# A change to a kernel

A Trainium2 kernel in Tile for eight cores. Each change is traced through the code before it is run; then its result is given, and at the end why.

## The inputs

From the reference program:

~~~python
kernel_name = 'mk_prb_d1_jaxref_r8_c470a9'
~~~

The reference program's inputs, by name, type and shape, before any split over the cores:

~~~text
L0_attn_x: bfloat16 [16, 512, 128]
L0_attn_Wq: bfloat16 [128, 1024]
L0_attn_Wk: bfloat16 [128, 1024]
L0_attn_Wv: bfloat16 [128, 1024]
L0_attn_Wo: bfloat16 [1024, 128]
L0_attn_bo: bfloat16 [128]
L0_attn_rel_pos_bias: bfloat16 [16, 128]
L0_ffn_wqkv: bfloat16 [2, 128, 1536]
L0_ffn_q_scale: bfloat16 [2, 64]
L0_ffn_k_scale: bfloat16 [2, 64]
L0_ffn_wo: bfloat16 [2, 512, 128]
L0_ffn_ln_g: bfloat16 [2, 128]
L0_ffn_ln_b: bfloat16 [2, 128]
L0_ffn_w1: bfloat16 [2, 128, 682]
L0_ffn_b1: bfloat16 [2, 682]
L0_ffn_w2: bfloat16 [2, 341, 128]
L0_ffn_b2: bfloat16 [2, 128]
~~~

## The kernel

This version passes the check below.

~~~python
import numpy as np
import ml_dtypes
from concourse import mybir
import concourse.bass as bass
from concourse.libnrt import PhysicalAddress, get_dma_mask_from_physical, logical_to_physical_core_id
A = mybir.AluOpType
AF = mybir.ActivationFunctionType
BF = mybir.dt.bfloat16
F32 = mybir.dt.float32
NEG = -1e30
RLO, RHI = 1e-30, 1e20
def input_shard_spec():
    return {"L0_attn_x": (("core_a", "core_b", "hbm"), None, None)}
def _consts():
    c = {}
    c["ident"] = np.eye(128)
    c["center"] = np.eye(128) - 1.0 / 128
    c["mean"] = np.full((128, 128), 1.0 / 128)
    r = np.arange(128)[:, None] - 64
    q = np.arange(64)[None, :]
    ok = (r <= q) & (q <= r + 64)
    m = np.where(ok, 0.0, NEG)
    m0 = np.where(ok & (r >= 0), 0.0, NEG)
    c["mask"] = np.concatenate([m0] + [m] * 7, axis=1)
    sel = np.zeros((128, 4, 128))
    for j in range(4):
        for p in range(128):
            for o in range(128):
                if o // 8 == j * 4 + p // 32:
                    sel[p, j, o] = 1.0
    c["sel"] = sel.reshape(128, 512)
    n, dh = 512, 64
    half_idx = np.arange(0, dh, 2, dtype=np.float32)
    inv_freq = (1.0 / 10000.0 ** (half_idx / dh)).astype(np.float32)
    t = np.arange(n, dtype=np.float32)
    fr = t[:, None] * inv_freq[None, :]
    base = (half_idx + 0.4 * dh) / (1.4 * dh)
    power = (t - n // 2) / 32.0
    sc = base[None, :] ** power[:, None]
    cos, sin = np.cos(fr), np.sin(fr)
    for nm, a in (("cq", cos * sc), ("sq", sin * sc), ("ck", cos / sc), ("sk", sin / sc)):
        c[nm] = np.tile(a.T, (4, 1))
    offs, parts, o = {}, [], 0
    for k, v in c.items():
        offs[k] = (o, v.shape[1])
        parts.append(v)
        o += v.shape[1]
    return offs, np.concatenate(parts, axis=1).astype(ml_dtypes.bfloat16)
def _maskq():
    qq = np.arange(64)[:, None]
    r = np.arange(128)[None, :] - 64
    ok = (r <= qq) & (qq <= r + 64)
    m = np.where(ok, 0.0, NEG)
    m0 = np.where(ok & (r >= 0), 0.0, NEG)
    top = np.concatenate([m0, m, m, m], axis=1)
    bot = np.concatenate([m, m, m, m], axis=1)
    return np.concatenate([top, bot], axis=0).astype(ml_dtypes.bfloat16)
def kernel(tc, ins, outs):
    nc = tc.nc
    out = outs[0]
    x = ins["L0_attn_x"]
    offs, cnp = _consts()
    cdram = nc.inline_tensor(cnp, name="kconst")
    mqdram = nc.inline_tensor(_maskq(), name="kmaskq")
    NC = cnp.shape[1]
    SMALL = offs["cq"][0]
    from contextlib import ExitStack
    with ExitStack() as es:
        cp = es.enter_context(tc.sbuf_pool(name="const", bufs=1))
        wp = es.enter_context(tc.sbuf_pool(name="work", bufs=2))
        pA = es.enter_context(tc.psum_pool(name="psA", bufs=4))
        pF = es.enter_context(tc.psum_pool(name="psF", bufs=2))
        cur = [0]
        def atile(shape=(128, 512), dt=F32):
            return pA.tile([*shape], dt, name="a", tag="a")
        def ftile(shape=(128, 512), dt=F32):
            return pF.tile([*shape], dt, name=f"f{cur[0]}", tag=f"f{cur[0]}")
        def nosync(frm, to):
            tc.add_manual_dep(frm, to.name, mybir.DependencyInfo(mybir.DependencyClass.NoSync, mybir.DependencyReason.DATA), reason="table order")
        def act(*a, **k):
            i = nc.scalar.activation(*a, **k)
            ins = getattr(i, "ins", i)
            return ins
        pes = ExitStack()
        pp = pes.enter_context(tc.sbuf_pool(name="pro", bufs=1))
        nc.scalar.preload_act_table_set("natural_log_exp_and_others")
        xt = pp.tile([128, 8, 128], BF, name="xt")
        nc.sync.dma_start(out=xt[:].rearrange("p (b m) c -> p b m c", b=2), in_=x[:, :, :].rearrange("b (p m) c -> p b m c", m=4))
        cs = cp.tile([128, SMALL], BF, name="cs")
        ct = pp.tile([128, NC - SMALL], BF, name="ct")
        nc.scalar.dma_start(out=cs[:, :SMALL], in_=cdram[:, :SMALL])
        def C(k):
            o, n = offs[k]
            return cs[:, o:o + n] if o < SMALL else ct[:, o - SMALL:o - SMALL + n]
        zt = cp.tile([128, 128], BF, name="zt")
        nc.vector.memset(zt[:], 0.0)
        wup = atile()
        for _ in range(9):
            nc.tensor.matmul(wup[:].rearrange("p (k f) -> p k f", k=4), zt[:], zt[:].unsqueeze(1).to_broadcast([128, 4, 128]), start=True, stop=True)
        wraw = []
        wvf = []
        for l in range(2):
            wraw.append(pp.tile([128, 1024], BF, name=f"wraw{l}"))
            wvf.append(cp.tile([128, 512], BF, name=f"wvf{l}"))
        wq = cp.tile([128, 1024], BF, name="wq")
        wk = cp.tile([128, 1024], BF, name="wk")
        wv = cp.tile([128, 1024], BF, name="wv")
        nc.sync.dma_start(out=wraw[0][:], in_=ins["L0_ffn_wqkv"][0, :, 0:1024])
        nc.scalar.dma_start(out=wv[:], in_=ins["L0_attn_Wv"][:, :])
        nc.sync.dma_start(out=wvf[0][:], in_=ins["L0_ffn_wqkv"][0, :, 1024:1536])
        nc.scalar.dma_start(out=wq[:], in_=ins["L0_attn_Wq"][:, :])
        nc.sync.dma_start(out=wk[:], in_=ins["L0_attn_Wk"][:, :])
        nc.sync.dma_start(out=ct[:], in_=cdram[:, SMALL:])
        rows = pp.tile([32, 128], BF, name="rows")
        nc.vector.memset(rows[:], 0.0)
        relb = cp.tile([16, 128], BF, name="relb")
        for ti, nm in enumerate(("L0_ffn_q_scale", "L0_ffn_k_scale")):
            src = ins[nm][:, :].rearrange("l (f d) -> (l f) d", f=2).unsqueeze(1).to_broadcast([4, 4, 32])
            nc.sync.dma_start(out=rows[ti * 4:ti * 4 + 4, :].rearrange("r (h d) -> r h d", h=4), in_=src)
        nc.sync.dma_start(out=rows[8:10, :], in_=ins["L0_ffn_ln_g"][:, :])
        nc.sync.dma_start(out=rows[10:12, :], in_=ins["L0_ffn_ln_b"][:, :])
        nc.sync.dma_start(out=rows[12:14, :], in_=ins["L0_ffn_b2"][:, :])
        b1v = ins["L0_ffn_b1"][:, :].rearrange("l (a j) -> (l a) j", a=2)
        for k, n in enumerate((128, 128, 85)):
            nc.sync.dma_start(out=rows[14 + k * 4:18 + k * 4, 0:n], in_=b1v[:, k * 128:k * 128 + n])
        nc.sync.dma_start(out=relb[:], in_=ins["L0_attn_rel_pos_bias"][:, :])
        nc.sync.dma_start(out=wraw[1][:], in_=ins["L0_ffn_wqkv"][1, :, 0:1024])
        nc.sync.dma_start(out=wvf[1][:], in_=ins["L0_ffn_wqkv"][1, :, 1024:1536])
        w1a = pp.tile([128, 2, 682], BF, name="w1a")
        nc.sync.dma_start(out=w1a[:], in_=ins["L0_ffn_w1"][:, :, :].rearrange("l p c -> p l c"))
        w1s = [w1a[:, 0], w1a[:, 1]]
        wo2, w2s = [], []
        for l in range(2):
            t = cp.tile([128, 4, 128], BF, name=f"wo2{l}")
            nc.sync.dma_start(out=t[:], in_=ins["L0_ffn_wo"][l, :, :].rearrange("(k p) c -> p k c", p=128))
            wo2.append(t)
            t = cp.tile([128, 3, 128], BF, name=f"w2{l}")
            nc.sync.dma_start(out=t[:, 0:2, :], in_=ins["L0_ffn_w2"][l, 0:256, :].rearrange("(k p) c -> p k c", p=128))
            nc.sync.dma_start(out=t[:85, 2, :], in_=ins["L0_ffn_w2"][l, 256:341, :])
            w2s.append(t)
        wo = cp.tile([128, 8, 128], BF, name="wo")
        nc.sync.dma_start(out=wo[:], in_=ins["L0_attn_Wo"][:, :].rearrange("(k p) c -> p k c", p=128))
        bob = cp.tile([128, 2, 128], BF, name="bob")
        nc.sync.dma_start(out=bob[:, 0, :], in_=ins["L0_attn_bo"][:].partition_broadcast(128))
        nc.sync.dma_start(out=bob[:, 1, :], in_=ins["L0_ffn_b2"][1, :].partition_broadcast(128))
        GW = [512, 512]
        gath = [nc.dram_tensor(f"gath{b}", [8, 128, GW[b]], BF) for b in range(2)]
        xcopy = nc.dram_tensor("xcopy", [128, 1024], BF)
        gx = nc.dram_tensor("gx", [8, 128, 1024], BF)
        def zero_gath(b, after):
            flat = gath[b][:, :, :].flatten()
            i = nc.sync.dma_start(out=flat[0:524288].rearrange("(q k f) -> q k f", q=128, f=128), in_=zt[:].unsqueeze(1).to_broadcast([128, 32, 128]))
            nosync(getattr(i, "ins", i), getattr(after, "ins", after))
        ident = C("ident")
        eps5 = cp.tile([128, 1], F32, name="eps5")
        nc.vector.memset(eps5[:], 1e-5)
        eps30 = cp.tile([128, 1], F32, name="eps30")
        nc.vector.memset(eps30[:], 1e-30)
        st = cp.tile([128, 8, 6], F32, name="st")
        mv = cp.tile([128, 8, 2], F32, name="mv")
        lv = cp.tile([128, 8], F32, name="lv")
        rs = cp.tile([128, 8], F32, name="rs")
        xn = pp.tile([128, 8, 128], BF, name="xn")
        xnT = cp.tile([128, 1024], BF, name="xnT")
        hT0 = cp.tile([128, 2, 512], BF, name="hT")
        nc.gpsimd.memset(hT0[64:128, :, 0:1], 0.0)
        def input_norm(b):
            ts = range(b * 4, b * 4 + 4)
            for t in ts:
                nc.vector.bn_stats(out=st[:, t, :], in_=xt[:, t, :])
            for t in ts:
                nc.vector.bn_aggr(out=mv[:, t, :], in_=st[:, t, :])
            act(lv[:, b * 4:b * 4 + 4], mv[:, b * 4:b * 4 + 4, 1], AF.Ln, bias=eps5[:, 0:1])
            act(rs[:, b * 4:b * 4 + 4], lv[:, b * 4:b * 4 + 4], AF.Exp, scale=-0.5)
            for t in ts:
                nc.vector.tensor_scalar(out=xn[:, t, :], in0=xt[:, t, :], scalar1=mv[:, t, 0:1], scalar2=rs[:, t:t + 1],
                                        op0=A.subtract, op1=A.mult)
            xnp = ftile([128, 512], BF)
            for t in ts:
                nc.tensor.transpose(xnp[:, (t - b * 4) * 128:(t - b * 4 + 1) * 128], xn[:, t, :], ident)
            nc.vector.tensor_copy(xnT[:, b * 512:(b + 1) * 512].rearrange("c (p m) -> c p m", m=4), xnp[:].rearrange("c (m p) -> c p m", m=4))
            shift_into(hT0, xnT, b, nc.vector)
        def shift_into(dst, src, b, eng):
            eng.tensor_copy(dst[0:64, b, :], src[0:64, b * 512:(b + 1) * 512])
            eng.tensor_copy(dst[64:128, b, 1:512], src[64:128, b * 512:b * 512 + 511])
        HB = [(0, 128), (128, 128), (256, 85)]
        wqk = []
        tabs = []
        w1p = []
        b1p = []
        for l in range(2):
            wqk.append(cp.tile([128, 2, 2, 2, 128], BF, name=f"wqk{l}"))
            tabs.append(cp.tile([128, 2, 2, 2, 512], BF, name=f"tab{l}"))
        def permute_qk(l):
            for ty in range(2):
                for g in range(2):
                    nc.gpsimd.tensor_copy(
                        wqk[l][:, ty, g].rearrange("p f (h d) -> p f h d", h=4),
                        wraw[l][:, ty * 512 + g * 256:ty * 512 + g * 256 + 256].rearrange("p (h f d) -> p f h d", h=4, f=2))
        def tables(l, eng):
            tt = tabs[l]
            for ty, (cn, sn) in enumerate((("cq", "sq"), ("ck", "sk"))):
                ia, ib = ty * 4 + l * 2, ty * 4 + l * 2 + 1
                for k, nm, v, c in ((0, cn, cv, ia), (0, cn, cv, ib), (1, sn, ncv, ib), (1, sn, cv, ia)):
                    half = 1 if (k == 0) == (c == ib) else 0
                    eng.tensor_scalar(out=tt[:, ty, k, half, :], in0=C(nm), scalar1=v[:, c:c + 1], scalar2=None, op0=A.mult)
        permute_qk(0)
        input_norm(0)
        input_norm(1)
        KP = [cp.tile([128, 2, 2, 576], BF, name=f"KP{b}") for b in range(2)]
        QP = [cp.tile([128, 2, 2, 512], BF, name=f"QP{b}") for b in range(2)]
        VO = [cp.tile([128, 4, 8, 65], BF, name=f"VO{b}") for b in range(2)]
        VE = [cp.tile([128, 4, 8, 65], BF, name=f"VE{b}") for b in range(2)]
        VA = cp.tile([128, 8, 16, 65], BF, name="VA")
        for b in range(2):
            nc.gpsimd.memset(KP[b][:, :, :, 0:64], 0.0)
            nc.gpsimd.memset(VO[b][:, :, :, 64:65], 1.0)
            nc.gpsimd.memset(VE[b][0:64, 0, :, :], 0.0)
        nc.gpsimd.memset(VA[:, :, :, 64:65], 1.0)
        gT2 = cp.tile([128, 3, 2, 512], BF, name="gT")
        rcs = cp.tile([128, 64, 4], F32, name="rcs")
        guard = [False]
        def normalize(o, dst, k):
            rc = rcs[:, k, :].unsqueeze(2)
            nc.vector.reciprocal(rc, o[:, :, 64:65])
            nc.vector.tensor_tensor(out=dst, in0=o[:, :, 0:64], in1=rc.to_broadcast([128, 4, 64]), op=A.mult)
        rnd = {}
        def ffn_qkv(l, b):
            h = hT0[:, b, :]
            XS = {}
            SQS = {}
            for ty in range(2):
                for g in range(2):
                    X = wp.tile([128, 2, 512], BF, name="X", bufs=8)
                    SQ = wp.tile([128, 2, 512], BF, name="SQ", bufs=3)
                    XS[ty, g] = X
                    SQS[ty, g] = SQ
                    for f in range(2):
                        p = ftile()
                        nc.tensor.matmul(p[:], wqk[l][:, ty, g, f, :], h, start=True, stop=True)
                        if f and l == 0 and b == 0:
                            nc.vector.tensor_copy(X[:, f, :], p[:])
                        else:
                            act(X[:, f, :], p[:], AF.Copy)
                    nc.vector.tensor_tensor(out=SQ[:], in0=X[:], in1=X[:], op=A.mult)
                    yield
            pn = ftile()[:]
            i = 0
            for ty in range(2):
                for g in range(2):
                    for f in range(2):
                        nc.tensor.matmul(pn, C("sel")[:, (ty * 2 + g) * 128:(ty * 2 + g + 1) * 128], SQS[ty, g][:, f, :],
                                         start=(i == 0), stop=(i == 7))
                        i += 1
            yield
            act(pn, pn, AF.Ln, bias=eps30[:, 0:1])
            rn = wp.tile([128, 512], BF, name="rn", bufs=2)
            act(rn[:], pn, AF.Exp, scale=-0.5)
            nc.vector.tensor_scalar(out=rn[:], in0=rn[:], scalar1=1e12, scalar2=None, op0=A.min)
            RN = wp.tile([128, 4, 512], BF, name="RN", bufs=1)
            for j in range(4):
                rnd[l, b] = nc.sync.dma_start(out=RN[:, j, :], in_=rn[j * 32:j * 32 + 32:8, :].unsqueeze(1).to_broadcast([4, 32, 512]))
            for m in range(4):
                p = ftile()
                nc.tensor.matmul(p[:], h[:, m * 128:(m + 1) * 128], wvf[l][:], start=True, stop=True)
                act(VO[b][:, m, :, 0:64], p[:].rearrange("p (h d) -> p h d", h=8), AF.Copy)
                yield
            nc.sync.dma_start(out=VE[b][64:128, :], in_=VO[b][0:64, :])
            nc.sync.dma_start(out=VE[b][0:64, 1:4], in_=VO[b][64:128, 0:3])
            for g in range(2):
                for ty in range(2):
                    Xv = XS[ty, g][:]
                    XH = XS[ty, g]
                    eng = nc.gpsimd if g else nc.vector
                    nc.vector.tensor_tensor(out=XH[:], in0=Xv, in1=RN[:, ty * 2 + g:ty * 2 + g + 1, :].to_broadcast([128, 2, 512]), op=A.mult)
                    m1 = wp.tile([128, 2, 512], BF, name="m1", bufs=1)
                    m2 = wp.tile([128, 2, 512], BF, name=f"m2{g}", bufs=1)
                    nc.vector.tensor_tensor(out=m1[:], in0=XH[:], in1=tabs[l][:, ty, 0], op=A.mult)
                    eng.tensor_tensor(out=m2[:], in0=XH[:, ::-1, :], in1=tabs[l][:, ty, 1], op=A.mult)
                    dst = QP[b][:, g] if ty == 0 else KP[b][:, g, :, 64:576]
                    nc.vector.tensor_tensor(out=dst, in0=m1[:], in1=m2[:], op=A.add)
        def ffn_attn(l, b):
            O = wp.tile([128, 4, 512], BF, name="Of", bufs=2)
            Pj = {}
            def sim(g, hp):
                S = [ftile(), ftile()]
                for h in range(2):
                    nc.tensor.matmul(S[h][:], ident, C("mask"), start=True, stop=False)
                for w in range(8):
                    for f in range(2):
                        for hh in range(2):
                            h = hp * 2 + hh
                            nc.tensor.matmul(S[hh][:, w * 64:w * 64 + 64],
                                             KP[b][32 * h:32 * h + 32, g, f, w * 64:w * 64 + 128],
                                             QP[b][32 * h:32 * h + 32, g, f, w * 64:w * 64 + 64],
                                             start=False, stop=(f == 1 and w == 7), tile_position=(32 * h, 0))
                for hh in range(2):
                    P = wp.tile([128, 512], BF, name=f"Pf{b}", bufs=2)
                    act(P[:], S[hh][:], AF.Exp, scale=8.0)
                    Pj[g, hp, hh] = P
            def sim_max(g, hp):
                for hh in range(2):
                    h = hp * 2 + hh
                    S = ftile([128, 4, 128])
                    nc.tensor.matmul(S[:], ident, maskq, start=True, stop=False)
                    for w in range(8):
                        for f in range(2):
                            nc.tensor.matmul(S[(w % 2) * 64:(w % 2) * 64 + 64, w // 2, :],
                                             QP[b][32 * h:32 * h + 32, g, f, w * 64:w * 64 + 64],
                                             KP[b][32 * h:32 * h + 32, g, f, w * 64:w * 64 + 128],
                                             start=False, stop=(f == 1 and w >= 6), tile_position=(32 * h, (w % 2) * 64))
                    mx = wp.tile([128, 4, 1], F32, name="mx", bufs=2)
                    nc.vector.tensor_reduce(out=mx[:, :, 0], in_=S[:], op=A.max, axis=mybir.AxisListType.X)
                    nc.vector.tensor_tensor(out=S[:], in0=S[:], in1=mx[:].to_broadcast([128, 4, 128]), op=A.subtract)
                    E = wp.tile([128, 2, 512], BF, name="SQ", bufs=3)
                    act(E[:, 0, :], S[:].rearrange("p m k -> p (m k)"), AF.Exp, scale=8.0)
                    tp = ftile([128, 512], BF)
                    for m in range(4):
                        nc.tensor.transpose(tp[:, m * 128:(m + 1) * 128], E[:, 0, m * 128:(m + 1) * 128], ident)
                    P = wp.tile([128, 512], BF, name=f"Pf{b}", bufs=2)
                    nc.vector.tensor_copy(P[:], tp[:])
                    Pj[g, hp, hh] = P
            def pv(g, hp):
                for hh in range(2):
                    P = Pj.pop((g, hp, hh))
                    o_ = ftile()
                    nc.tensor.matmul(o_[:], ident, C("mask"), start=True, stop=True)
                    o = o_[:, 0:260].rearrange("p (m d) -> p m d", m=4)
                    hd = g * 4 + hp * 2 + hh
                    for w in range(8):
                        V = VE[b] if w % 2 == 0 else VO[b]
                        nc.tensor.matmul(o[(w % 2) * 64:(w % 2) * 64 + 64, w // 2, :], P[:, w * 64:w * 64 + 64],
                                         V[:, w // 2, hd, :], start=True, stop=True)
                    normalize(o, O[:, :, hd * 64:hd * 64 + 64], 32 + l * 16 + b * 8 + hd)
            js = [(g, hp) for g in range(2) for hp in range(2)]
            for j in js:
                (sim_max if guard[0] else sim)(*j)
                yield
                pv(*j)
                yield
            yield from ffn_o(l, b, O)
        def ffn_o(l, b, O):
            OT = O
            tps = [ftile([128, 2, 512], BF), ftile([128, 2, 512], BF)]
            for k in range(4):
                for m in range(4):
                    nc.tensor.transpose(tps[k // 2][:, k % 2, m * 128:(m + 1) * 128], O[:, m, k * 128:(k + 1) * 128], ident)
            nc.vector.tensor_copy(OT[:, 0:2, :], tps[0][:])
            act(OT[:, 2:4, :], tps[1][:], AF.Copy)
            yield
            y = ftile()[:]
            for k in range(4):
                nc.tensor.matmul(y, wo2[l][:, k, :], OT[:, k, :], start=(k == 0), stop=(k == 3))
            res = xnT if l == 0 else x2T[0]
            nc.vector.tensor_tensor(out=x1[:, b * 512:(b + 1) * 512], in0=y, in1=res[:, b * 512:(b + 1) * 512], op=A.add)
            shift_into(h20, x1, b, nc.vector)
            yield
        h20 = cp.tile([128, 2, 512], BF, name="h2")
        nc.gpsimd.memset(h20[64:128, :, 0:1], 0.0)
        hns = cp.tile([128, 2, 512], BF, name="hns")
        def ffn_ln(l, b):
            hc, va = ftile()[:], ftile()[:]
            nc.tensor.matmul(hc, C("center"), h20[:, b, :], start=True, stop=True)
            sq = wp.tile([128, 512], BF, name="lsq", bufs=1)
            act(sq[:], hc, AF.Square)
            nc.tensor.matmul(va, C("mean"), sq[:], start=True, stop=True)
            act(va, va, AF.Ln, bias=eps5[:, 0:1])
            rstd = wp.tile([128, 512], BF, name="rstd", bufs=1)
            act(rstd[:], va, AF.Exp, scale=-0.5)
            nc.vector.tensor_tensor(out=hns[:, b, :], in0=hc, in1=rstd[:], op=A.mult)
            yield
        def ffn_mlp(l, b):
            gp = None
            for k, (o, n) in enumerate(HB):
                pg = ftile()
                nc.tensor.matmul(pg[:n, :], w1p[l][:, 341 + o:341 + o + n], hns[:, b, :], start=True, stop=True)
                gi = act(gT2[:n, k, b, :], pg[:n, :], AF.Gelu, bias=b1p[l][:n, 3 + k:4 + k])
                if gp is not None:
                    nosync(gi, gp)
                gp = gi
            t = nc.scalar.preload_act_table_set("natural_log_exp_and_others")
            t = getattr(t, "ins", t)
            nosync(t, gi)
            yield
            for k, (o, n) in enumerate(HB):
                pa = ftile()
                nc.tensor.matmul(pa[:n, :], w1p[l][:, o:o + n], hns[:, b, :], start=True, stop=True)
                nc.vector.scalar_tensor_tensor(out=gT2[:n, k, b, :], in0=pa[:n, :], scalar=b1p[l][:n, k:k + 1], in1=gT2[:n, k, b, :],
                                               op0=A.add, op1=A.mult)
            yield
            if l == 0:
                y = ftile()[:]
                for k, (o, n) in enumerate(HB):
                    nc.tensor.matmul(y, w2s[l][:n, k, :], gT2[:n, k, b, :], start=(k == 0), stop=(k == 2))
                nc.vector.scalar_tensor_tensor(out=x2T[0][:, b * 512:(b + 1) * 512], in0=y, scalar=b2f[:, l:l + 1],
                                               in1=x1[:, b * 512:(b + 1) * 512], op0=A.add, op1=A.add)
                shift_into(hT0, x2T[0], b, nc.vector)
                yield
        def attn_v(t):
            for hf in range(2):
                p = atile()
                nc.tensor.matmul(p[:], xnT[:, t * 128:(t + 1) * 128], wv[:, hf * 512:(hf + 1) * 512], start=True, stop=True)
                act(VA[:, t, hf * 8:hf * 8 + 8, 0:64], p[:].rearrange("p (h d) -> p h d", h=8), AF.Copy)
        Ps = {}
        QKs = {}
        def attn_qk(b, pr):
            QK = wp.tile([128, 2, 512], BF, name="QK", bufs=2)
            QKs[b, pr] = QK
            for i, w in enumerate((wq, wk)):
                p = atile()
                nc.tensor.matmul(p[:], w[:, pr * 128:(pr + 1) * 128], xnT[:, b * 512:(b + 1) * 512], start=True, stop=True)
                if i:
                    act(QK[:, i, :], p[:], AF.Copy)
                else:
                    nc.vector.tensor_copy(QK[:, i, :], p[:])
        SEGS = [[(0, 512, 0)], [(1, 384, 0), (3, 128, 384)], [(2, 256, 0)]]
        def attn_s(b, pr, i):
            QK = QKs[b, pr]
            if i == 0:
                Ps[b, pr] = wp.tile([128, 2, 3, 512], BF, name="Pa", bufs=3)
            P = Ps[b, pr]
            S = [atile(), atile()]
            tot = 0
            for kb, n, o in SEGS[i]:
                tot += n
                for h in range(2):
                    nc.tensor.matmul(S[h][:, o:o + n], QK[64 * h:64 * h + 64, 1, kb * 128:(kb + 1) * 128],
                                     QK[64 * h:64 * h + 64, 0, kb * 128:kb * 128 + n], start=True, stop=True)
            for h in range(2):
                act(P[:, h, i, 0:tot], S[h][:, 0:tot], AF.Exp, scale=1.0 / 64)
            eb = EB[:, pr * 2:pr * 2 + 2, ::-1]
            nc.gpsimd.tensor_tensor(out=P[:, :, i, 0:256], in0=P[:, :, i, 0:256], in1=eb, op=A.mult)
            if i == 1:
                nc.gpsimd.tensor_tensor(out=P[:, :, 1, 384:512], in0=P[:, :, 1, 384:512], in1=EB[:, pr * 2:pr * 2 + 2, 255:127:-1], op=A.mult)
        def attn_s_max(b, pr):
            QK = QKs[b, pr]
            P = Ps[b, pr] = wp.tile([128, 2, 3, 512], BF, name="Pa", bufs=3)
            B = wp.tile([128, 2, 512], BF, name="X", bufs=8)
            nc.sync.dma_start(out=B[:], in_=bass.AP(tensor=bscr, offset=pr * 2 * 640, ap=[[1, 128], [640, 2], [1, 512]]))
            for h in range(2):
                for qt in range(4):
                    n = (qt + 1) * 128
                    S = atile()
                    nc.tensor.matmul(S[:, 0:n], QK[64 * h:64 * h + 64, 0, qt * 128:n], QK[64 * h:64 * h + 64, 1, 0:n], start=True, stop=False)
                    nc.tensor.matmul(S[:, 0:n], flip, B[:, h, 512 - n:512], start=False, stop=True)
                    mx = wp.tile([128, 4, 1], F32, name="mx", bufs=2)
                    nc.vector.tensor_reduce(out=mx[:, 0:1, 0], in_=S[:, 0:n], op=A.max, axis=mybir.AxisListType.X)
                    nc.vector.tensor_scalar(out=mx[:, 1, :], in0=mx[:, 0, :], scalar1=-1.0 / 64, scalar2=None, op0=A.mult)
                    E = wp.tile([128, 2, 512], BF, name="SQ", bufs=3)
                    act(E[:, 0, 0:n], S[:, 0:n], AF.Exp, scale=1.0 / 64, bias=mx[:, 1, :])
                    tp = atile([128, 512], BF)
                    for kb in range(qt + 1):
                        nc.tensor.transpose(tp[:, kb * 128:(kb + 1) * 128], E[:, 0, kb * 128:(kb + 1) * 128], ident)
                    for kb in range(qt + 1):
                        dst = P[:, h, kb, (qt - kb) * 128:(qt - kb + 1) * 128] if kb < 3 else P[:, h, 1, 384:512]
                        nc.vector.tensor_copy(dst, tp[:, kb * 128:(kb + 1) * 128])
        OAs = {}
        def attn_pv(b, pr, h):
            P = Ps[b, pr]
            if h == 0:
                OAs[b, pr] = wp.tile([128, 4, 128], BF, name="OA", bufs=2)
            else:
                Ps.pop((b, pr))
            OA = OAs[b, pr]
            o = atile([128, 4, 65])
            hd = pr * 2 + h
            for qt in range(4):
                for kb in range(qt + 1):
                    if kb < 3:
                        lt = P[:, h, kb, (qt - kb) * 128:(qt - kb + 1) * 128]
                    else:
                        lt = P[:, h, 1, 384:512]
                    nc.tensor.matmul(o[:, qt, :], lt, VA[:, b * 4 + kb, hd, :], start=(kb == 0), stop=(kb == qt))
            normalize(o, OA[:, :, h * 64:h * 64 + 64], b * 16 + hd)
        def attn_tp(b, pr):
            OA = OAs.pop((b, pr))
            tp = atile([128, 512], BF)
            for m in range(4):
                nc.tensor.transpose(tp[:, m * 128:(m + 1) * 128], OA[:, m, :], ident)
            nc.vector.tensor_copy(OT0[:, pr, :], tp[:])
        ot = [cp.tile([128, GW[b]], BF, name=f"outt{b}") for b in range(2)]
        def attn_out(b):
            y = atile([128, 4, 128])
            for m in range(4):
                for k in range(8):
                    nc.tensor.matmul(y[:, m, :], OT0[:, k, m::4], wo[:, k, :], start=(k == 0), stop=(k == 7))
            nc.vector.tensor_tensor(out=xb[:, b * 4:b * 4 + 4, :], in0=y[:], in1=xb[:, b * 4:b * 4 + 4, :], op=A.add)
        def final(b):
            y = ftile([128, 4, 128])
            for m in range(4):
                ops = [(gT2[:n, k, b, m::4], w2s[1][:n, k, :]) for k, (o, n) in enumerate(HB)]
                ops += [(x1[:, b * 512 + m:(b + 1) * 512:4], ident)]
                for i, (l_, r_) in enumerate(ops):
                    nc.tensor.matmul(y[:, m, :], l_, r_, start=(i == 0), stop=(i == len(ops) - 1))
            nc.vector.tensor_tensor(out=ot[b][:, 0:512].rearrange("p (m c) -> p m c", m=4), in0=y[:], in1=xb[:, b * 4:b * 4 + 4, :], op=A.add)
        cnt = cp.tile([128, 4], F32, name="cnt")
        cntb = cp.tile([128, 2], BF, name="cntb")
        def in_range(v, lo, hi, acc):
            g = wp.tile([128, 256], BF, name="rng", bufs=1)
            n, p = v.shape[1], v.shape[0]
            nc.vector.tensor_scalar(out=g[0:p, 0:n], in0=v, scalar1=lo, scalar2=None, op0=A.is_ge)
            nc.vector.scalar_tensor_tensor(out=g[0:p, 0:n], in0=v, scalar=hi, in1=g[0:p, 0:n], op0=A.is_le, op1=A.mult)
            nc.vector.tensor_reduce(out=acc, in_=g[0:p, 0:n], op=A.add, axis=mybir.AxisListType.X)
        I32 = mybir.dt.int32
        myfl = cp.tile([1, 1], I32, name="myfl")
        fl = cp.tile([1, 8], I32, name="fl")
        nc.vector.memset(fl[:], 0)
        def check_sums():
            in_range(rcs[:].rearrange("p k m -> p (k m)"), RLO, RHI, cnt[:, 0:1])
            nc.vector.tensor_tensor(out=cntb[:, 0:1], in0=cnt[:, 0:1], in1=cnt[:, 1:2], op=A.add)
            bad = ftile([128, 4])
            nc.tensor.matmul(bad[:, 0:1], C("mean"), cntb[:, 0:1], start=True, stop=True)
            nc.vector.tensor_scalar(out=myfl[:], in0=bad[0:1, 0:1], scalar1=272.0, scalar2=-128.0, op0=A.subtract, op1=A.mult)
        pairs = [(b, pr) for b in range(2) for pr in range(8)]
        outdone = [False, False]
        def attn_units():
            attn_qk(*pairs[0])
            yield
            for t in range(4):
                attn_v(t)
                yield
            for i in range(16 + 2):
                prev = pairs[i - 2] if i >= 2 else None
                if i + 1 < 16:
                    attn_qk(*pairs[i + 1])
                    yield
                if i < 16:
                    attn_s(*pairs[i], 0)
                    yield
                if prev:
                    attn_pv(*prev, 0)
                    yield
                if i < 16:
                    attn_s(*pairs[i], 1)
                    yield
                if prev:
                    attn_pv(*prev, 1)
                    yield
                if i < 16:
                    attn_s(*pairs[i], 2)
                    yield
                if prev:
                    b, pr = prev
                    attn_tp(b, pr)
                    yield
                    if pr == 7:
                        attn_out(b)
                        outdone[b] = True
                        yield
                if 2 <= i < 6:
                    attn_v(4 + i - 2)
                    yield
        def ffn_units(b):
            for l in range(2):
                yield from ffn_qkv(l, b)
                yield from ffn_attn(l, b)
                yield from ffn_ln(l, b)
                yield from ffn_mlp(l, b)
        outv = out[:, :, :].rearrange("(r b) (p m) c -> b r p (m c)", b=2, m=4)
        def gather(cc, b):
            for arm in tc.SwitchCoreId([mybir.EngineType.Pool], n=512):
                node = arm.node_id_4
                phys = [logical_to_physical_core_id(arm.logical - arm.logical % 8 + r, node, trn_type="TRN2") for r in range(8)]
                rank = arm.logical % 8
                to = PhysicalAddress.from_phys(phys[0], node_id=node)
                if b:
                    cc.remote_dma(fl[0:1, rank:rank + 1], myfl[:], remote_sem=cc.sems[2], pid=to.pnc, routing_id=to.rid,
                                  dma_engine_mask=get_dma_mask_from_physical(phys[rank], phys[0]))
                cc.remote_dma(gath[b][rank, :, :], ot[b][:], remote_sem=cc.sems[b], pid=to.pnc, routing_id=to.rid,
                              dma_engine_mask=get_dma_mask_from_physical(phys[rank], phys[0]))
                if b == 0:
                    cc.remote_dma(gx[rank, :, :], xcopy[:, :], remote_sem=cc.sems[b], pid=to.pnc, routing_id=to.rid,
                                  dma_engine_mask=get_dma_mask_from_physical(phys[rank], phys[0]))
                if rank == 0:
                    tot = (2 - b) * sum(bin(get_dma_mask_from_physical(p, phys[0])).count("1") for p in phys)
                    if b:
                        cc.wait_inc(cc.sems[2], tot, acquire=[fl[:]])
                    cc.wait_inc(cc.sems[b], tot, acquire=[gath[b][:, :, :]] + ([] if b else [gx[:, :, :]]))
        def store(b):
            i = nc.sync.dma_start(out=outv[b], in_=gath[b][:, :, 0:512])
            after = rnd[1, 1]
            nosync(getattr(i, "ins", i), getattr(after, "ins", after))
        au, f0, f1 = attn_units(), ffn_units(0), ffn_units(1)
        def steps(g, n=1):
            cur[0] = 1 if g is f1 else 0
            for _ in range(n):
                if next(g, "end") == "end":
                    return False
            return True
        steps(f0, 4)
        cvp = atile([128, 32], BF)
        nc.tensor.transpose(cvp[:], rows[:], ident[0:32, 0:32])
        cv = cp.tile([128, 32], F32, name="cv")
        nc.vector.tensor_copy(cv[:], cvp[:])
        ncv = cp.tile([128, 8], F32, name="ncv")
        nc.vector.tensor_scalar(out=ncv[:], in0=cv[:, 0:8], scalar1=-1.0, scalar2=None, op0=A.mult)
        lnbb = cp.tile([128, 2], BF, name="lnbb")
        nc.vector.tensor_copy(lnbb[:], cv[:, 10:12])
        lngf = cv[:, 8:10]
        b2f = cv[:, 12:14]
        tables(0, nc.vector)
        permute_qk(1)
        tables(1, nc.gpsimd)
        for l in range(2):
            bp = atile([128, 6])
            nc.vector.memset(bp[:], 0.0)
            for ag in range(2):
                for k, (o, n) in enumerate(HB):
                    nc.tensor.matmul(bp[:n, ag * 3 + k:ag * 3 + k + 1], w1s[l][:, ag * 341 + o:ag * 341 + o + n],
                                     lnbb[:, l:l + 1], start=True, stop=True)
            bb = cp.tile([128, 6], F32, name=f"b1p{l}")
            nc.vector.tensor_tensor(out=bb[:].rearrange("p (a k) -> p a k", a=2), in0=bp[:].rearrange("p (a k) -> p a k", a=2), in1=cv[:, 14:26].rearrange("p (k l a) -> p l a k", k=3, l=2)[:, l], op=A.add)
            b1p.append(bb)
            t = cp.tile([128, 682], BF, name=f"w1p{l}")
            nc.vector.tensor_scalar(out=t[:], in0=w1s[l], scalar1=lngf[:, l:l + 1], scalar2=None, op0=A.mult)
            w1p.append(t)
        xb = cp.tile([128, 8, 128], F32, name="xb")
        nc.gpsimd.tensor_tensor(out=bob[:, 0, :], in0=bob[:, 0, :], in1=bob[:, 1, :], op=A.add)
        nc.gpsimd.tensor_tensor(out=xb[:], in0=xt[:], in1=bob[:, 0:1, :].to_broadcast([128, 8, 128]), op=A.add)
        nb0 = cp.tile([16, 1], F32, name="nb0")
        nc.vector.tensor_scalar(out=nb0[:], in0=relb[:, 0:1], scalar1=-1.0 / 64, scalar2=None, op0=A.mult)
        erow = cp.tile([16, 384], BF, name="erow")
        nc.vector.memset(erow[:, 0:128], 1.0)
        nc.vector.memset(erow[:, 256:384], 0.0)
        act(erow[:, 128:256], relb[:], AF.Exp, scale=1.0 / 64, bias=nb0[:, 0:1])
        erow_d = erow[:, 128:256]
        escr = nc.dram_tensor("escr", [16, 384], BF)
        nc.sync.dma_start(out=escr[:, :], in_=erow[:])
        EB = cp.tile([128, 16, 256], BF, name="EB")
        hank = bass.AP(tensor=escr, offset=0, ap=[[1, 128], [384, 16], [1, 256]])
        nc.sync.dma_start(out=EB[:], in_=hank)
        pes.close()
        cp2 = es.enter_context(tc.sbuf_pool(name="const2", bufs=1, reuse_waits="tile"))
        x1 = cp2.tile([128, 1024], BF, name="x1T")
        x1T = [x1, x1]
        x2T = [cp2.tile([128, 1024], BF, name="x2T")]
        OT0 = cp2.tile([128, 8, 512], BF, name="OTA")
        OTA = [OT0, OT0]
        nc.vector.memset(cnt[:], 0.0)
        in_range(erow_d, 1e-8, 1e8, cnt[0:16, 1:2])
        order = [f0] * 5
        order += [f0, f1] * 60
        nf, na = 125, 120
        fi, ai = 4, 0
        alive = {0: True, 1: True}
        for g in order + [f0, f1] * 20:
            which = 0 if g is f0 else 1
            if alive[which]:
                alive[which] = steps(g)
                fi += alive[which]
            while ai * nf < (fi - 10) * na and steps(au):
                ai += 1
        while not outdone[0]:
            steps(au)
        zero_gath(0, rnd[0, 1])
        zero_gath(1, rnd[0, 1])
        i = nc.sync.dma_start(out=xcopy[:, :], in_=x[:, :, :].flatten().rearrange("(p f) -> p f", p=128))
        nosync(getattr(i, "ins", i), rnd[0, 1].ins)
        cur[0] = 0
        final(0)
        with tc.collective(replica_groups=[list(range(8))], shared_outs=[g_[:, :, :] for g_ in gath + [gx]] + [fl[:]], sems=3) as cc:
            cc.wait_entry_barrier(synchronizes=[g_[:, :, :] for g_ in gath + [gx]] + [fl[:]])
            gather(cc, 0)
            store(0)
            while steps(au):
                pass
            cur[0] = 1
            check_sums()
            final(1)
            gather(cc, 1)
            store(1)
        fi32 = cp2.tile([1, 2], I32, name="fi32")
        nc.vector.tensor_reduce(out=fi32[:, 0:1], in_=fl[:], op=A.max, axis=mybir.AxisListType.X)
        nc.vector.tensor_scalar(out=fi32[:, 1:2], in0=fi32[:, 0:1], scalar1=1.0, scalar2=None, op0=A.min)
        redo = nc.values_load(fi32[0:1, 1:2], min_val=0, max_val=1, skip_runtime_bounds_check_because="the value is a count clamped to 1")
        gxb = gx[:, :, :].rearrange("r p f -> (r p f)").rearrange("(b p m c) -> b p m c", b=16, p=128, m=4)
        outb = out[:, :, :].rearrange("b (p m) c -> b p m c", m=4)
        with tc.If(redo > 0, preferred_fallthrough_block=False):
            guard[0] = True
            cur[0] = 0
            maskq = EB[:, 0:2, :].rearrange("p a b -> p (a b)")
            nc.sync.dma_start(out=maskq, in_=mqdram[:, :])
            flip = EB[:, 2, 0:128]
            nc.vector.tensor_copy(flip, ident[:, ::-1])
            brow = wp.tile([128, 2, 512], BF, name="m1", bufs=1)[:].rearrange("p a b -> p (a b)")
            nc.vector.memset(brow[0:16, 512:640], NEG)
            nc.vector.tensor_copy(brow[0:16, 0:384], relb[:, 0:1].to_broadcast([16, 384]))
            nc.vector.tensor_copy(brow[0:16, 384:512], relb[:])
            bscr = nc.dram_tensor("bscr", [16, 640], BF)
            nc.sync.dma_start(out=bscr[:, :], in_=brow[0:16, 0:640])
            with tc.For_i(0, 16, 1) as bi:
                xf_ = wp.tile([128, 2, 512], BF, name="X", bufs=8)
                xf = xf_[:, 0, :].rearrange("p (m c) -> p m c", m=4)
                nf_ = wp.tile([128, 2, 512], BF, name="X", bufs=8)
                nf = nf_[:, 0, :].rearrange("p (m c) -> p m c", m=4)
                nc.sync.dma_start(out=xf, in_=gxb[bass.ds(bi, 1)].rearrange("o p m c -> (o p) m c"))
                nc.gpsimd.tensor_tensor(out=xb[:, 0:4, :], in0=xf, in1=bob[:, 0:1, :].to_broadcast([128, 4, 128]), op=A.add)
                for t in range(4):
                    nc.vector.bn_stats(out=st[:, t, :], in_=xf[:, t, :])
                    nc.vector.bn_aggr(out=mv[:, t, :], in_=st[:, t, :])
                act(lv[:, 0:4], mv[:, 0:4, 1], AF.Ln, bias=eps5[:, 0:1])
                act(rs[:, 0:4], lv[:, 0:4], AF.Exp, scale=-0.5)
                xp = atile([128, 512], BF)
                for t in range(4):
                    nc.vector.tensor_scalar(out=nf[:, t, :], in0=xf[:, t, :], scalar1=mv[:, t, 0:1], scalar2=rs[:, t:t + 1],
                                            op0=A.subtract, op1=A.mult)
                    nc.tensor.transpose(xp[:, t * 128:(t + 1) * 128], nf[:, t, :], ident)
                nc.vector.tensor_copy(xnT[:, 0:512].rearrange("c (p m) -> c p m", m=4), xp[:].rearrange("c (m p) -> c p m", m=4))
                shift_into(hT0, xnT, 0, nc.vector)
                for _ in ffn_units(0):
                    pass
                for t in range(4):
                    attn_v(t)
                for pr in range(8):
                    attn_qk(0, pr)
                    attn_s_max(0, pr)
                    attn_pv(0, pr, 0)
                    attn_pv(0, pr, 1)
                    attn_tp(0, pr)
                attn_out(0)
                final(0)
                nc.sync.dma_start(out=outb[bass.ds(bi, 1)].rearrange("o p m c -> (o p) m c"), in_=ot[0][:].rearrange("p (m c) -> p m c", m=4))
~~~

## The check

Each version is built for the chip and then run in the instruction-level simulator with its race detector on. The run must end, and the outputs must be finite and agree with the reference within bounds. A version can fail by a data race, a semaphore race, a deadlock, NaN or inf, wrong values, a read of memory that it has not written, or a refusal by the build. The simulator fills memory that was never written with NaN and refuses most reads of bytes that still belong to an earlier tile. Tile gives a tile its slot at its first write; tiles of one tag take their slots in the order in which the code first writes them, while other ready work may be reordered; a deadlock over slots is found when the kernel is built.

## Change 1, to the kernel above

~~~diff
--- before.py
+++ after.py
@@ -282,22 +282,37 @@
         def ffn_attn(l, b):
             O = wp.tile([128, 4, 512], BF, name="Of", bufs=2)
             Pj = {}
-            def sim(g, hp):
-                S = [ftile(), ftile()]
-                for h in range(2):
-                    nc.tensor.matmul(S[h][:], ident, C("mask"), start=True, stop=False)
-                for w in range(8):
+            def sim(g, hf):
+                S = [ftile([128, 2, 256]), ftile([128, 2, 256])]
+                for pr in range(2):
+                    nc.tensor.matmul(S[pr][:], ident, C("mask")[:, hf * 256:hf * 256 + 256].unsqueeze(1).to_broadcast([128, 2, 256]), start=True, stop=False)
+                for w in range(4):
+                    ww = hf * 4 + w
                     for f in range(2):
-                        for hh in range(2):
-                            h = hp * 2 + hh
-                            nc.tensor.matmul(S[hh][:, w * 64:w * 64 + 64],
-                                             KP[b][32 * h:32 * h + 32, g, f, w * 64:w * 64 + 128],
-                                             QP[b][32 * h:32 * h + 32, g, f, w * 64:w * 64 + 64],
-                                             start=False, stop=(f == 1 and w == 7), tile_position=(32 * h, 0))
-                for hh in range(2):
-                    P = wp.tile([128, 512], BF, name=f"Pf{b}", bufs=2)
-                    act(P[:], S[hh][:], AF.Exp, scale=8.0)
-                    Pj[g, hp, hh] = P
+                        for h in range(4):
+                            nc.tensor.matmul(S[h // 2][:, h % 2, w * 64:w * 64 + 64],
+                                             KP[b][32 * h:32 * h + 32, g, f, ww * 64:ww * 64 + 128],
+                                             QP[b][32 * h:32 * h + 32, g, f, ww * 64:ww * 64 + 64],
+                                             start=False, stop=(f == 1 and w == 3), tile_position=(32 * h, 0))
+                for pr in range(2):
+                    P = wp.tile([128, 2, 256], BF, name=f"Pf{b}", bufs=2)
+                    act(P[:], S[pr][:], AF.Exp, scale=8.0)
+                    Pj[g, hf, pr] = P
+            def pv(g, hf):
+                for pr in range(2):
+                    P = Pj.pop((g, hf, pr))
+                    o_ = ftile()
+                    o = o_[:, 0:260].rearrange("p (h m d) -> p h m d", h=2, m=2)
+                    hd = g * 4 + pr * 2
+                    for h in range(2):
+                        for w in range(4):
+                            V = VE[b] if w % 2 == 0 else VO[b]
+                            nc.tensor.matmul(o[(w % 2) * 64:(w % 2) * 64 + 64, h, w // 2, :], P[:, h, w * 64:w * 64 + 64],
+                                             V[:, hf * 2 + w // 2, hd + h, :], start=True, stop=True)
+                    rc = rcs[:, 32 + l * 16 + b * 8 + g * 4 + hf * 2 + pr, :].rearrange("p (h m) -> p h m", h=2).unsqueeze(3)
+                    nc.vector.reciprocal(rc, o[:, :, :, 64:65])
+                    dst = O[:, hf * 2:hf * 2 + 2, hd * 64:hd * 64 + 128].rearrange("p m (h d) -> p h m d", h=2)
+                    nc.vector.tensor_tensor(out=dst, in0=o[:, :, :, 0:64], in1=rc.to_broadcast([128, 2, 2, 64]), op=A.mult)
             def sim_max(g, hp):
                 for hh in range(2):
                     h = hp * 2 + hh
@@ -320,11 +335,10 @@
                     P = wp.tile([128, 512], BF, name=f"Pf{b}", bufs=2)
                     nc.vector.tensor_copy(P[:], tp[:])
                     Pj[g, hp, hh] = P
-            def pv(g, hp):
+            def pv_max(g, hp):
                 for hh in range(2):
                     P = Pj.pop((g, hp, hh))
                     o_ = ftile()
-                    nc.tensor.matmul(o_[:], ident, C("mask"), start=True, stop=True)
                     o = o_[:, 0:260].rearrange("p (m d) -> p m d", m=4)
                     hd = g * 4 + hp * 2 + hh
                     for w in range(8):
@@ -336,7 +350,7 @@
             for j in js:
                 (sim_max if guard[0] else sim)(*j)
                 yield
-                pv(*j)
+                (pv_max if guard[0] else pv)(*j)
                 yield
             yield from ffn_o(l, b, O)
         def ffn_o(l, b, O):
~~~

### Trace

1. The hunks in order.
 - `sim(g, hf)`: the second loop index is now a half of the windows. Two PSUM tiles `[128, 2, 256]` come from tag `f{cur}`. The mask matmul reads a 256-column half of `C("mask")`, broadcast twice. The window loop covers 4 windows, 2 values of `f` and 4 heads into `S[h // 2][:, h % 2, ...]`.
 - Exp writes `P` `[128, 2, 256]` under tag `Pf{b}`, keyed `(g, hf, pr)`.
 - New `pv(g, hf)`: two heads share one `o_` bank, one reciprocal goes to `rcs`, and one multiply goes to `O`.
 - The old `pv` becomes `pv_max` and loses its `ident`/mask matmul into `o_`.
 - The call site picks `pv_max` or `pv` by `guard[0]`.

2. Mask operand. For `hf = 0` it is columns 0:256, holding `m0, m, m, m`; for `hf = 1` it is columns 256:512, holding `m` four times. The broadcast gives 2×256 = 512 moving columns into 512 fp32 = 2048 bytes, one bank. It is `start=True` over all 128 partitions, so every column's bit is set and the later `start=False` matmuls add to the mask. `cs` holds `mask`, because `SMALL = offs["cq"][0]` lies beyond it. Closes.

3. Window indices. With `ww = hf * 4 + w`, the first trip (`hf=0, w=0`) reads KP 0:128 and QP 0:64. A middle trip (`hf=1, w=0`) has `ww = 4` and reads KP 256:384 and QP 256:320. The last has `ww = 7` and reads KP 448:576 and QP 448:512. KP has 576 columns and QP 512. The output `w * 64 : w * 64 + 64` ends at 256. Values and bounds close.

4. Which PE row tile writes which bank? For `w=0, f=0` the issue order is:
 - h=0: `S[0][:, 0, 0:64]`, operands on partitions 0:32, `tile_position=(0, 0)`.
 - h=1: `S[0][:, 1, 0:64]`, operands on partitions 32:64, `tile_position=(32, 0)`.
 - h=2: `S[1][:, 0, 0:64]`, `(64, 0)`.
 - h=3: `S[1][:, 1, 0:64]`, `(96, 0)`.

 `S[0]` is one tile of exactly one bank. Heads 0 and 1 therefore write the same bank on all four quadrants from two different row tiles, one right after the other. In the removed code `S[hh]` received only head `hp * 2 + hh`, so one bank had one row tile throughout.

5. Does anything order h=0 and h=1? No semaphore stands between them: both are TensorE instructions on the same PSUM tensor, and Tile gives two TensorE instructions queue order only. The Trainium skill, on PSUM, states that different row tiles cannot access the same bank at the same time, that software must synchronize them, and that two such writes to one bank × quadrant raise the collision error. The disjoint columns (0:64 against 256:320) do not help, since the rule goes by bank × quadrant.

6. Could in-order matmuls still keep them apart? The Trainium skill's TensorE page says matmuls start and complete in program order, but also that matmuls in different row groups run concurrently, starting about 4 ns apart. A matmul of 64 columns streams for about 27 ns warm, so h=1 is writing while h=0 still writes. Start order does not separate them. The pair recurs for each `w` and `f`, and for h=2 with h=3 in `S[1]`. The mask matmul before them uses all rows of the array, so the conflict is among the head matmuls. This is a PSUM bank conflict.

7. Slots. `sim` takes two `f` tiles and two `Pf{b}` tiles; `pv` takes one `f` tile per `pr`, first written by its first matmul. The counts per call equal the previous ones, and `Pf` stays 1024 bytes per partition. The consumers free them: Exp frees `S`, the PV matmuls free `P`. No cycle.

8. New `pv`. `o` covers 2×2×65 = 260 columns. For `w = 0..3`, rows `(w % 2) * 64` and `m = w // 2` give both halves of each `m`, for both `h`, so all 260 columns on 128 partitions are written before `reciprocal` reads them. K is 128, so there is only one row tile; even and odd `w` are different column tiles on disjoint partitions, which the same page allows in one bank. Each matmul is complete in itself with `start=True`, so cleared bits harm no partial sum. V: `ww % 2 == w % 2` and `ww // 2 = hf * 2 + w // 2`, as indexed; the maximum is 3. Closes.

9. Normalization. The `rcs` index adds `g * 4 + hf * 2 + pr`, 0 to 7, so the eight rows per `(l, b)` are all still written; the four values are 2 heads × 2 blocks. `check_sums` counts the same 256 entries per partition. `dst` is `O[:, hf*2:hf*2+2, hd*64:hd*64+128]` viewed as `p h m d`, shape `[128, 2, 2, 64]`, matching `in0`. VectorE takes one PSUM input and one SBUF input, which is legal. The `O` regions for `g, hf, pr` tile the 4×512 exactly.

10. `pv_max` without the mask matmul. Its eight windows write `o` for `m = 0..3`, both halves, 65 columns each; `normalize` reads only those 260 columns. Nothing else read the mask fill. `sim_max` keys `(g, hp, hh)`, matching `pv_max`. Closes.

11. Weighing. Arithmetic, indices, slots and written bytes all close. The fault found is step 4: adjacent matmuls from row tiles 0 and 32 (and 64 and 96) into one bank with only queue order, in every ordinary `sim` call from the first. It precedes any value comparison. The forecast is a race report of the PSUM bank kind.

Verdict before the run: it fails with a data race (chance of passing: 6 in 100).

### Result

The version failed with a data race.

~~~text
concourse.bass_interp.WorkerRaceCondition: Worker process crashed during simulation: 1 (exit code 1), 2 (exit code 1), 3 (exit code 1), 4 (exit code 1), 5 (exit code 1), 6 (exit code 1), 7 (exit code 1), 8 (exit code 1)
Worker 1 raised bass_rust.PsumBankConflict: PSUM bank conflict (core 0): PE WRITE(f0_432) and the earlier PE WRITE(f0_432) both use PSUM bank 5, partitions 0-31, and nothing orders them: the earlier instruction is PE instruction #188 and engine PE is only synchronized with PE instructions through #178. PSUM collision: two Tensor Engine matmuls from different row tiles (stationary operands at SBUF partitions 0 and 32, tiling mode 32x128) write the same PSUM bank quadrant (partitions 0-127 and 0-127) without ordering. The PE array runs different row tiles of one tiling mode concurrently; on trn2 [cut]
Prior Instruction I-436 :  PE Matmult out=[dt.float32@f0_432_set:[[512, 128], [1, 64]]] in=[dt.bfloat16@QP0_237_set:[[2048, 32], [1, 64]], dt.bfloat16@KP0_235_set:[[2304, 32], [1, 128]]] start_tensor_calc=False stop_tensor_calc=False tile_size=(32, 128) tile_position=(0, 0) ldweights=False  layer=timed_kernel
Current Instruction I-437 :  PE Matmult out=[dt.float32@f0_432_set+256:[[512, 128], [1, 64]]] in=[dt.bfloat16@QP0_237_set+65536:[[2048, 32], [1, 64]], dt.bfloat16@KP0_235_set+73728:[[2304, 32], [1, 128]]] start_tensor_calc=False stop_tensor_calc=False tile_size=(32, 128) tile_position=(32, 0) ldweights=False  layer=timed_kernel
Prior Instruction Traceback:
File "kernel.py", line 663, in kernel
alive[which] = steps(g)
File "kernel.py", line 601, in steps
if next(g, "end") == "end":
File "kernel.py", line 570, in ffn_units
yield from ffn_attn(l, b)
File "kernel.py", line 351, in ffn_attn
(
~~~

## Trying a fix

Step 4 found it: I-436 is its h=0 and I-437 its h=1, row tiles 0 and 32, both in f0_432 (bank 5), with offset 256 being the second head's columns. A repair can give each bank one row tile; heads 2 and 3 collide alike.

~~~diff
--- before.py
+++ after.py
@@ -284,18 +284,20 @@
             Pj = {}
             def sim(g, hf):
-                S = [ftile([128, 2, 256]), ftile([128, 2, 256])]
                 for pr in range(2):
-                    nc.tensor.matmul(S[pr][:], ident, C("mask")[:, hf * 256:hf * 256 + 256].unsqueeze(1).to_broadcast([128, 2, 256]), start=True, stop=False)
-                for w in range(4):
-                    ww = hf * 4 + w
-                    for f in range(2):
-                        for h in range(4):
-                            nc.tensor.matmul(S[h // 2][:, h % 2, w * 64:w * 64 + 64],
-                                             KP[b][32 * h:32 * h + 32, g, f, ww * 64:ww * 64 + 128],
-                                             QP[b][32 * h:32 * h + 32, g, f, ww * 64:ww * 64 + 64],
-                                             start=False, stop=(f == 1 and w == 3), tile_position=(32 * h, 0))
-                for pr in range(2):
+                    S = [ftile([128, 256]), ftile([128, 256])]
+                    for hh in range(2):
+                        nc.tensor.matmul(S[hh][:], ident, C("mask")[:, hf * 256:hf * 256 + 256], start=True, stop=False)
+                    for w in range(4):
+                        ww = hf * 4 + w
+                        for f in range(2):
+                            for hh in range(2):
+                                h = pr * 2 + hh
+                                nc.tensor.matmul(S[hh][:, w * 64:w * 64 + 64],
+                                                 KP[b][32 * h:32 * h + 32, g, f, ww * 64:ww * 64 + 128],
+                                                 QP[b][32 * h:32 * h + 32, g, f, ww * 64:ww * 64 + 64],
+                                                 start=False, stop=(f == 1 and w == 3), tile_position=(32 * h, 0))
                     P = wp.tile([128, 2, 256], BF, name=f"Pf{b}", bufs=2)
-                    act(P[:], S[pr][:], AF.Exp, scale=8.0)
+                    for hh in range(2):
+                        act(P[:, hh, :], S[hh][:], AF.Exp, scale=8.0)
                     Pj[g, hf, pr] = P
             def pv(g, hf):
~~~

Each score bank now takes one head, so one row tile besides the full-row mask matmul. The second pair of heads reuses the two slots after Exp has read the first pair, and no later tile is needed to free them. P and the shared pv stay as they were. The remaining risk is a fault hidden behind the first, most likely in the new pv without its mask fill or in its four-dimensional views; both count out correctly. Chance of passing: 85 in 100.

The patched version passed the check.

The pass confirms the cure: no score tile takes writes from two 32-row tiles, a slot is reused only after an Exp has read it, and the halved windows and shared `pv` stay. One row tile per bank was not the only possible repair, since a wait between the row tiles would order them too. Four 256-column Exps replace two of 512 per call, half of each score bank goes unused, and heads 2 and 3 wait for slots freed by the first pair's Exps, so the four heads are no longer interleaved. The pass does not show that the guarded branch with `pv_max` was entered, and the patched version was not run on a chip.

## Why change 1 failed

The deciding rule stands in the message and on the Trainium skill's PSUM page: different row tiles may not write one bank quadrant at the same time, and software must order them. Before the change, `S[hh]` took only head `hp * 2 + hh`, so one row tile per bank protected these lines.

A chip would be harmed too: the page reports, as measured, error 1004 at four or more fp32 columns per matmul. These matmuls write 64.

The trace in hindsight. Steps 4 to 6 decided it, and they hold. Recounted: 256 columns per head, 64 per matmul, about 27 ns at 2.4 GHz, and, per `(l, b)`, 4 calls of `pv` × 2 values of `pr` = 8 `rcs` rows of 2 heads × 2 blocks = 4 values each, as step 9 counts. The failing version reached the simulator, so no deadlock over slots was found, which agrees with step 7. The patched version keeps the new `pv` and its normalization and passed, which bears out steps 8 and 9; step 10 rests on reading the code alone, since nothing shown says that the guarded branch ran.

To carry over. When matmuls with different row `tile_position` values are regrouped so that several heads share a PSUM tile, check that each bank quadrant takes writes from only one row tile of a tiling mode, or that a wait separates them; disjoint columns and queue order do not suffice.
